# A change to a kernel

A Trainium2 kernel in raw Bass. Each change is traced through the code before it is run; then its result is given, and at the end why.

## The inputs

From the reference program:

~~~python
kernel_name = 'mk_vit_tower_cls_d1_tok_img1024_r4_1208ae'
~~~

The reference program's inputs, by name, type and shape:

~~~text
x: float32 [8, 64, 256, 4]
cls_tok: float32 [1, 1, 256]
L0_tok_Wq_w: float32 [64, 64]
L0_tok_Wq_b: float32 [64]
L0_tok_Wk_w: float32 [64, 64]
L0_tok_Wk_b: float32 [64]
L0_tok_Wv_w: float32 [64, 64]
L0_tok_Wv_b: float32 [64]
L0_tok_w_bias: float32 [256, 256]
L0_tok_out_w: float32 [256, 256]
L0_tok_out_b: float32 [256]
L0_tok_ln_g: float32 [256]
L0_tok_ln_b: float32 [256]
L0_tok_local_mask: bool [256, 256]
L0_attn_w_qkv: float32 [256, 3072]
L0_attn_reattn_w: float32 [16, 16]
L0_attn_ln_gamma: float32 [16]
L0_attn_ln_beta: float32 [16]
L0_attn_w_out: float32 [1024, 256]
L0_attn_b_out: float32 [256]
L0_ffn_w_gate: float32 [1024, 256]
L0_ffn_w_up: float32 [1024, 256]
L0_ffn_w_down: float32 [256, 1024]
~~~

## The kernel

This version passes the check below. Parts that the changes do not touch are left out, as marked.

~~~python
from contextlib import ExitStack
import concourse.bass as bass
from concourse import mybir
F32 = mybir.dt.float32
BF16 = mybir.dt.bfloat16
U8 = mybir.dt.uint8
U32 = mybir.dt.uint32
ALU = mybir.AluOpType
ACT = mybir.ActivationFunctionType
AX = mybir.AxisListType.X
P = 128
B = 8
T = 256
TT = T // P
M = 256
MC = M // P
F = 64
H = 16
DH = 64
HP = H // 2
INNER = H * DH
QG = 8
# ... lines 23 to 25 left out
AW = T + 2
CQ, ONE = P, P + 1
NMIX = TT * 2 * 2
NO = HP // 2
FI = 1024
FK = FI // P
SCALE = float(DH) ** -0.5
# ... lines 33 to 46 left out
        self.sem, self.n = sem, len(steps)
        self.order = {s: i + 1 for i, s in enumerate(steps)}
        assert len(self.order) == self.n
    def at(self, b, step):
        return b * self.n + self.order[step]
    def before(self, b, step):
        return b * self.n + self.order[step] - 1
def is_(b, n):
    return isinstance(b, int) and b == n
def build(nc, t):
    with ExitStack() as ctx:
# ... lines 58 to 61 left out
        def stage(name, steps):
            return Stage(sem(name), steps)
        ident = sb("ident", [P, P])
        ident_bf = sb("ident_bf", [P, P], BF16)
        ones = sb("ones", [P, P])
# ... lines 67 to 70 left out
        w_kv_tok = sb("w_kv_tok", [P, 2 * P])
# ... lines 72 to 83 left out
        w_mix16 = sb("w_mix16", [H, H])
# ... lines 85 to 92 left out
        xt = sb("xt", [P, MC, T])
        xr = sb("xr", [P, TT, M])
        kv = sb("kv", [P, TT, MC, 2, P])
# ... lines 96 to 101 left out
        xnv = sb("xnv", [P, MC, T])
# ... lines 103 to 123 left out
        pq = sb("pq", [H, T + 1])
        pckt = sb("pckt", [H, T + 1])
# ... lines 126 to 132 left out
        an = sb("an", [P, TT, H, AW])
        s32 = sb("s32", [P, TT, H])
# ... lines 135 to 140 left out
        kv_row = kv[0:H, :, :, :, :].rearrange("p t c a d -> p (t c a d)")
        s257, cln, cw = (kv_row[:, i * (T + 1):(i + 1) * (T + 1)] for i in range(3))
        cvar = s257
        ack = sb("ack", [H + 1, T + 1])
        v = sb("v", [P, TT, INNER])
        obias = sb("obias", [P, HP])
        ot = sb("ot", [P, HP, T + 1])
# ... lines 148 to 160 left out
        ah = sb("ah", [P, TT])
# ... lines 162 to 167 left out
        xqt = sb("xqt", [P, MC, T], BF16)
        hq = sb("hq", [P, FI], BF16)
        hqt = sb("hqt", [P, FK, P], BF16)
# ... lines 171 to 176 stand in the diff
        s_w2 = sem("s_w2")
        s_w3 = sem("s_w3")
        s_xt = sem("s_xt")
# ... lines 180 to 182 left out
        def ffn_stages(tag, tiles):
            each = range(tiles)
            x_part = ["st", "ag", "ve", "n", "am", "amc", "sx", "sxs", "cg", "cgh", "cu", "cgu", "q1", "q2"]
            h_part = ["t", "hh", "ah", "th", "s2", "s2u", "cd", "r1", "r2"]
            order = [(x, 0) for x in x_part + h_part] + [(x, tt) for tt in each[1:] for x in x_part]\
                + [("o", 0)] + [(x, tt) for tt in each[1:] for x in h_part + ["o"]]
            return dict(
                pe=stage(f"pe_{tag}", [(x, tt) for tt in each for x in ("xt", "gu", "ht", "dn")]),
                act=stage(f"act_{tag}", [(x, tt) for tt in each for x in ("xt", "tanh", "ht")]),
                dve=stage(f"dve_{tag}", order),
                pool=stage(f"pool_{tag}", [("rs", tt) for tt in each]))
        setup_dve = stage("setup_dve", [
            "qz", "ones", "nh", "er", "ack", "hbq", "wb", "rm", "rms", "ctr", "mix", "rm16", "rms16",
            "ctr16", "cst", "cag", "cve", ("abs", 0), ("abs", 1), ("abs", 2), "cn", "ct", "mean", "meanc", "wsc",
            "qc", "kc", ("ukp", 0), ("uk", 0), ("ukp", 1), ("uk", 1), ("uqp", 0), ("uq", 0), ("uqp", 1),
            ("uq", 1), "scp", "scr", "scd", "scc", "vg", "vb", "vbt", "z", "one_col"])
        setup_act = stage("setup_act", ["ew"])
# ... lines 200 to 207 stand in the diff
        pool_a = stage("pool_a", ["res", ("ekv", 0), ("ekv", 1), "rs", "g", "b", "rs2"])
        pool_h = stage("pool_h", ["hold"])
        pool_x = stage("pool_x", ["xnv"])
        pe_s = stage("pe_s", ["class", ("qk", 0)]
                     + [x for p in pairs for x in ([("qk", p + 1)] if p < HP - 1 else []) + [("s", p)]] + ["pt"])
        act_s = stage("act_s", [("q", 0)] + [x for p in pairs for x in
# ... lines 214 to 216 left out
        dve_s = stage("dve_s", ["sck", "sq", "mq", "nq", ("k", 0)]
                      + [x for p in pairs for x in
                         ([("k", p + 1)] if p < HP - 1 else []) + [("mx", p), ("nb", p)]
                         + ([("d", p // 2)] if p % 2 else [])
                         + ([(f, p // 2 - 1) for f in finish] if p and p % 2 == 0 else [])]
                      + [(f, NGRP - 1) for f in finish] + ["rq", "pq", "pckt"])
# ... lines 223 to 229 stand in the diff
                + (["qn1", "qn2", "qn3", "cn1", "cn2", "cn3", "qa", "ca"] if n == 3 else [])\
                + [(x, n) for x in ("n1", "n2", "n3", "a")] + {0: ["qv"], 1: ["cvc"]}.get(n, [])
        pe_r, act_r, dve_r = stage("pe_r", r_order), stage("act_r", sq_order), stage("dve_r", a_order)
        o_steps = [("o", it, g) for it in range(TT) for g in range(NO)]
        pe_o = stage("pe_o", o_steps[:NO] + [("out", 0)] + o_steps[NO:] + [("out", 1)])
        act_o = stage("act_o", o_steps)
        dve_o = stage("dve_o", [("ob", g) for g in range(NO)] + [("h3", 0), ("h3", 1)])
        pool_o = stage("pool_o", ["oc", "ac"])
        pe_v = stage("pe_v", [(tt, hf) for tt in range(TT) for hf in range(2)])
        act_v = stage("act_v", [(tt, hf) for tt in range(TT) for hf in range(2)])
        ff = ffn_stages("f", TT)
        fc = ffn_stages("fc", 1)
        pe_c = stage("pe_c", ["out"])
        dve_c = stage("dve_c", ["h3"])
# ... lines 244 to 247 left out
        raw = [an[:, 0, 0:8, 0:T], an[:, 0, 8:16, 0:T], an[:, 1, 0:8, 0:T]]
# ... lines 249 to 253 left out
        SETUP_SP = [
            (w_q_tok[:], t["w_q_tok"]), (w_kv_tok[:], t["w_kv_tok"]),
# ... lines 256 to 268 left out
        out_d = t["out"]
        block = ctx.enter_context(nc.Block())
        @block.sync
# ... lines 272 to 278 stand in the diff
                sp.dma_start(xr[:], t["x_tok"][b]).then_inc(s_xr, 16)
                if not is_(b, 0):
                    sp.dma_start(xt[:], t["x_t"][b]).then_inc(s_xt, 16)
            def regroup(b):
                for g in grps:
                    if g == 0:
                        if is_(b, 0):
                            sp.wait_ge(setup_pe.sem, setup_pe.at(0, "z"))
                        else:
                            sp.wait_ge(pe_r.sem, pe_r.at(b - 1, ("r", NMIX - 1)))
                    sp.wait_ge(dve_s.sem, dve_s.at(b, ("p", g)))
                    for j in range(GH):
                        for it in range(TT):
                            h = g * GH + j
                            sp.dma_start(pg[h * QG:(h + 1) * QG, it * IB:(it + 1) * IB, :],
                                         pst[:, g % 2, j, it, :]).then_inc(s_sh[g % 2], 16)
            def store(b):
                for tt in range(TT):
                    sp.wait_ge(ff["dve"].sem, ff["dve"].at(b, ("o", tt)))
                    sp.dma_start(out_d[b, 1 + tt * P:1 + (tt + 1) * P, :], h3[:, tt, :]).then_inc(s_out, 16)
            def iteration(b, do_scores, do_mixer):
                if do_scores:
# ... lines 301 to 306 left out
            sp.dma_start(xt[:], t["x_t"][0]).then_inc(s_xt, 16)
            for dst, src in SETUP_SP:
                sp.dma_start(dst, src).then_inc(s_w, 16)
# ... lines 310 to 314 left out
            with sp.Fori(1, B - 3) as b:
# ... lines 316 to 319 left out
            sp.wait_ge(fc["dve"].sem, fc["dve"].at(0, ("o", 0)))
            sp.dma_start(out_d[:, 0, :], h3[0:B, 0, :]).then_inc(s_out, 16)
            sp.wait_ge(s_out, 16 * (B * TT + 1))
        @block.tensor
        def _(pe):
# ... lines 325 to 330 stand in the diff
                    pe.wait_ge(dve_s.sem, dve_s.at(b - 1, "pckt"))
# ... lines 332 to 342 stand in the diff
                for two in range(2):
                    if two:
                        pe.wait_ge(pool_a.sem, pool_a.at(b, ("ekv", 1)))
                    for c in range(MC):
                        for st in range(TT):
                            last = mm(bank[two][:, c * T:(c + 1) * T], kv[:, st, c, two, :], ew_t[:, st, :],
                                      start=(st == 0), stop=(st == TT - 1))
                    last.then_inc(pe_a.sem, 1)
            def mixer_out(b):
                pe.wait_ge(dve_a.sem, dve_a.at(b, "y"))
                pe.wait_ge(act_a.sem, act_a.at(b, "tanh"))
                if not is_(b, 0) and not is_(b, 1):
                    pe.wait_ge(dve_o.sem, dve_o.at(b - 2, ("h3", 1)))
                for tt in range(TT):
                    for c in range(MC):
                        last = mm(bank[2][:, tt * M:(tt + 1) * M], yt[:, c, tt * P:(tt + 1) * P],
                                  tok_out_w[:, c, :], start=(c == 0), stop=(c == MC - 1))
                last.then_inc(pe_a.sem, 1)
            def mixer_turn(b):
# ... lines 362 to 368 stand in the diff
                last.then_inc(pe_a.sem, 1)
            def scores(b):
                pe.wait_ge(act_a.sem, act_a.at(b, "xt"))
# ... lines 372 to 378 stand in the diff
                                  u_q[:, c, :], start=(c == 0), stop=(c == MC - 1))
                for c in range(MC):
                    last = mm(bank[2][0:H, 64:64 + T], u_k[:, c, :], xnt[:, c, :],
                              start=(c == 0), stop=(c == MC - 1))
                last.then_inc(pe_s.sem, 1)
                def qk(p):
# ... lines 385 to 387 left out
                    elif p == 1:
# ... lines 389 to 391 left out
                    for two in range(2):
                        for c in range(MC):
                            last = mm(bank[2 * (p % 2) + two][:, 0:T],
# ... lines 395 to 397 left out
                def dots(p):
# ... lines 399 to 402 left out
                    elif not is_(b, 0):
                        pe.wait_ge(dve_r.sem, dve_r.at(b - 1, ("a", NMIX - 2 + p)))
                    for j in range(2):
                        for it in range(TT):
                            last = mm(big[p % 2][:, (j * TT + it) * T:(j * TT + it + 1) * T],
# ... lines 408 to 415 left out
            def turn_class(b):
                pe.wait_ge(dve_s.sem, dve_s.at(b, ("pck", NGRP - 1)))
                pe.wait_ge(dve_s.sem, dve_s.at(b, "sq"))
                for it in range(TT):
                    last = nc.tensor.transpose(bank[2][0:H, it * P:(it + 1) * P], pck[:, it, :], ident[:])
                last.then_inc(pe_s.sem, 1)
            def mix_class(b):
# ... lines 423 to 440 stand in the diff
                    pe.wait_ge(dve_r.sem, dve_r.at(b, ("a", n - 3)))
                elif n == 2:
                    if not is_(b, B - 1):
                        pe.wait_ge(dve_a.sem, dve_a.at(b + 1, "y"))
                elif n == 0:
                    for s in s_sh:
                        pe.wait_ge(s, 16 * GH * TT * (NGRP // 2) * (b + 1))
                    pe.wait_ge(act_s.sem, act_s.at(b, ("e", HP - 1)))
                    if not is_(b, 0):
                        pe.wait_ge(ff["dve"].sem, ff["dve"].at(b - 1, ("hh", 1)))
                for i in range(IB // 2):
                    last = mm(big[n % 3][:, i * P:(i + 1) * P],
                              pg[:, it * IB + hf * (IB // 2) + i, jt * P:(jt + 1) * P], w_mix[:],
                              start=True, stop=True)
                last.then_inc(pe_r.sem, 1)
            def values(b, tt, hf):
# ... lines 457 to 469 stand in the diff
            def attend(b, it, g):
# ... lines 471 to 478 stand in the diff
                        pe.wait_ge(act_v.sem, act_v.at(b, (1, 1)))
                    elif not is_(b, B - 1) and not is_(b, B - 2):
# ... lines 481 to 491 stand in the diff
            def project(b, it):
                pe.wait_ge(act_o.sem, act_o.at(b, ("o", it, NO - 1)))
                if it == 1 and not is_(b, B - 1):
                    pe.wait_ge(dve_s.sem, dve_s.at(b + 1, "pckt"))
                    if not is_(b, B - 2):
                        pe.wait_ge(act_a.sem, act_a.at(b + 2, "tanh"))
                dst = bank[2][:, it * M:(it + 1) * M]
                for p in range(HP):
                    mm(dst, ot[:, p, in_ot(it)], w_out[:, p, :], start=(p == 0), stop=False)
                mm(dst, ack[:, it * P:(it + 1) * P], z_cls[:], start=False, stop=True).then_inc(pe_o.sem, 1)
            def ffn(b, st, rows, tiles):
                def turn_x(tt):
                    if tt:
                        pe.wait_ge(st["dve"].sem, st["dve"].at(b, ("hh", tt - 1)))
                    elif st is fc:
                        pe.wait_ge(ff["dve"].sem, ff["dve"].at(B - 1, ("hh", 1)))
                    elif not is_(b, B - 1):
# ... lines 509 to 514 left out
                def gate_up(tt):
                    pe.wait_ge(st["act"].sem, st["act"].at(b, ("xt", tt)))
                    if st is ff and tt == 0 and is_(b, 0):
                        pe.wait_ge(setup_pool.sem, setup_pool.at(0, ("c", 2)))
                    for k, w in enumerate((w_gate, w_up)):
                        for hf in range(2):
                            for c in range(MC):
                                last = mm(big[k][0:rows, hf * 512:(hf + 1) * 512], xqt[:, c, tt * P:tt * P + rows],
                                          w[:, c, hf * 512:(hf + 1) * 512], start=(c == 0), stop=(c == MC - 1))
                    last.then_inc(st["pe"].sem, 1)
                def turn_h(tt):
# ... lines 526 to 528 left out
                    elif st is fc:
                        pe.wait_ge(ff["dve"].sem, ff["dve"].at(B - 1, ("o", 1)))
# ... lines 531 to 534 left out
                def down(tt):
                    pe.wait_ge(st["act"].sem, st["act"].at(b, ("ht", tt)))
                    for k in range(FK):
                        last = mm(bank[3][0:rows, 0:M], hqt[:, k, 0:rows], w_down[:, k, :],
# ... lines 539 to 543 left out
            mm(bank[3][:, 0:3], ones[:], w_mean[:], start=True, stop=True).then_inc(setup_pe.sem, 1)
# ... lines 545 to 549 left out
            for which in range(2):
                for hf in range(2):
                    for c in range(MC):
                        last = mm(big[which][:, hf * 512:(hf + 1) * 512], xnt[:, c, 0:P],
                                  w_qkv[:, c, which * INNER + hf * 512:which * INNER + (hf + 1) * 512],
                                  start=(c == 0), stop=(c == MC - 1))
                last.then_inc(setup_pe.sem, 1)
            for p in pairs:
                for c in range(MC):
                    last = mm(bank[2][:, p:p + 1], w_qkv[:, c, 2 * INNER + p * P:2 * INNER + (p + 1) * P],
                              xnt[:, c, 0:1], start=(c == 0), stop=(c == MC - 1))
            last.then_inc(setup_pe.sem, 1)
            pe.wait_ge(setup_dve.sem, setup_dve.at(0, "vbt"))
            for p in pairs:
# ... lines 564 to 594 stand in the diff
                attend(b, 1, 1)
                turn_h(0)
                attend(b, 1, 2)
                attend(b, 1, 3)
                project(b, 1)
                down(0)
                if do_mixer:
                    mixer_sums(b + 2)
                turn_x(1)
# ... lines 604 to 609 stand in the diff
                mixer_qkv(b)
                mixer_sums(b)
                mixer_out(b)
            mixer(0)
            mixer_turn(0)
# ... lines 615 to 620 stand in the diff
            iteration(B - 2, True, False)
            iteration(B - 1, False, False)
            pe.wait_ge(pool_o.sem, pool_o.at(B - 1, "ac"))
            for p in pairs:
                mm(bank[2][0:B, 0:M], otc[:, p, :], w_out[:, p, :], start=(p == 0), stop=False)
            mm(bank[2][0:B, 0:M], ackc[:], z_cls[:], start=False, stop=True).then_inc(pe_c.sem, 1)
# ... lines 627 to 632 left out
        def _(act):
            A = nc.scalar.activation
            def mixer_tanh(b):
                act.wait_ge(pe_a.sem, pe_a.at(b, "q"))
# ... lines 637 to 640 left out
                A(th[:], bank[2][:, :].rearrange("p (c l) -> p c l", c=MC), ACT.Tanh, bias=half_bq[:, 0:1],
                  scale=0.5).then_inc(act_a.sem, 1)
            def mixer_exp(b):
                for st in range(TT):
                    act.wait_ge(dve_a.sem, dve_a.at(b, ("kv", st)))
                    A(kv[:, st, :, 0, :], kv[:, st, :, 0, :], ACT.Exp).then_inc(act_a.sem, 1)
            def mixer_turned(b):
                act.wait_ge(pe_a.sem, pe_a.at(b, "xt"))
                if not is_(b, 0):
                    act.wait_ge(pe_s.sem, pe_s.at(b - 1, ("s", HP - 1)))
                    act.wait_ge(pool_x.sem, pool_x.at(b - 1, "xnv"))
                A(xnt[:], bank[2][:, :].rearrange("p (c l) -> p c l", c=MC), ACT.Copy).then_inc(act_a.sem, 1)
            def scores(b):
                def q(p):
                    act.wait_ge(pe_s.sem, pe_s.at(b, ("qk", p)))
                    A(qz[0:DH, p % 2, 0, :], bank[2 * (p % 2)][0:DH, 0:T], ACT.Copy)
                    A(qz[DH:P, p % 2, 1, :], bank[2 * (p % 2)][DH:P, 0:T], ACT.Copy).then_inc(act_s.sem, 1)
                q(0)
                for p in pairs:
# ... lines 660 to 665 left out
                    for j in range(2):
                        for it in range(TT):
                            h = 2 * p + j
                            last = A(pst[:, g % 2, h % GH, it, :],
                                     big[p % 2][:, (j * TT + it) * T:(j * TT + it + 1) * T], ACT.Exp,
                                     bias=nb[:, h, it:it + 1], scale=SCALE, accum_out=sums[:, h, it:it + 1])
                    last.then_inc(act_s.sem, 1)
                    if p % 2:
                        act.wait_ge(dve_s.sem, dve_s.at(b, ("d", g)))
                        hs = slice(g * GH, (g + 1) * GH)
                        A(eck[:, hs, :], dck[:, hs, :], ACT.Exp).then_inc(act_s.sem, 1)
                act.wait_ge(dve_s.sem, dve_s.at(b, "nq"))
                if not is_(b, 0):
                    act.wait_ge(pe_r.sem, pe_r.at(b - 1, "ca"))
                A(pq[:], sqc[:], ACT.Exp, bias=nq[:, 0:1], scale=SCALE, accum_out=sumq[:, 0:1]).then_inc(act_s.sem, 1)
            def mix(b, do_scores):
                nc.scalar.preload_act_table_set("natural_log_exp_and_others")
                def square(n):
                    act.wait_ge(pe_r.sem, pe_r.at(b, ("r", n)))
                    if n < 2 and not is_(b, 0):
                        act.wait_ge(ff["dve"].sem, ff["dve"].at(b - 1, ("r2", 1)))
                    A(sqb[:, n % 2, :], big[n % 3][:, :], ACT.Square, scale=0.25).then_inc(act_r.sem, 1)
                square(0)
                for n in mixes:
                    if n < NMIX - 1:
                        square(n + 1)
                    act.wait_ge(dve_r.sem, dve_r.at(b, ("v", n)))
                    A(y0[:, n % 2, :], var[:, n % 2, :], ACT.Ln, bias=eps_re[:, 0:1]).then_inc(act_r.sem, 1)
                    act.wait_ge(act_r.sem, act_r.at(b, ("ln", n)))
# ... lines 695 to 703 stand in the diff
                        act.wait_ge(act_r.sem, act_r.at(b, "qln"))
                        A(qy0[:], qln[:], ACT.Exp, scale=-0.5).then_inc(act_r.sem, 1)
                        act.wait_ge(dve_r.sem, dve_r.at(b, "cvc"))
# ... lines 707 to 723 stand in the diff
                    act.wait_ge(dve_o.sem, dve_o.at(b, ("ob", g)))
                if g == 0 and not is_(b, 0):
                    act.wait_ge(pool_o.sem, pool_o.at(b - 1, "oc"))
                    act.wait_ge(pe_o.sem, pe_o.at(b - 1, ("out", it)))
                dst = slice(0, P + 1) if it == 0 else in_ot(it)
# ... lines 729 to 742 stand in the diff
                  big0_bf[:, 0:MC * P].rearrange("p (c l) -> p c l", c=MC)[:, :, 0:rows],
                  ACT.Copy).then_inc(st["act"].sem, 1)
            def ffn_tanh(b, st, rows, tt):
                act.wait_ge(st["pe"].sem, st["pe"].at(b, ("gu", tt)))
                A(sqb[0:rows, tt, :], big[0][0:rows, :], ACT.Tanh, scale=cg_half[0:rows, tt:tt + 1])\
                    .then_inc(st["act"].sem, 1)
            def ffn_h(b, st, rows, tt):
# ... lines 750 to 752 left out
                A(hqt[:, :, 0:rows], bank3_bf[:, 0:FK * P].rearrange("p (k l) -> p k l", k=FK)[:, :, 0:rows],
                  ACT.Copy).then_inc(st["act"].sem, 1)
            def iteration(b, do_scores, do_mixer):
                mix(b, do_scores)
                if do_scores:
                    scores(b + 1)
# ... lines 759 to 766 stand in the diff
                attend(b, 1, 2)
                attend(b, 1, 3)
                ffn_x(b, ff, P, 1)
                ffn_tanh(b, ff, P, 1)
                ffn_h(b, ff, P, 1)
            for dst, src in SETUP_ACT:
                act.dma_start(dst, src).then_inc(s_w2, 16)
            for dst, src in SETUP_FFN:
# ... lines 775 to 786 stand in the diff
            iteration(B - 2, True, False)
            iteration(B - 1, False, False)
            ffn_x(0, fc, B, 0)
# ... lines 790 to 792 left out
        def _(dve):
# ... lines 794 to 815 left out
            def norm_apply(b, st, src, dst, rows, tiles, mv, rs, pool_st, pool_step):
                dve.wait_ge(pool_st.sem, pool_st.at(b, pool_step))
                r = slice(0, rows)
                for tt in tiles:
                    V.tensor_scalar(dst[r, tt, :], src[r, tt, :], mv[r, tt, 0:1], rs[r, tt:tt + 1],
                                    ALU.subtract, ALU.mult).then_inc(st.sem, 1)
            def mixer_in(b):
                if not is_(b, 0):
                    dve.wait_ge(pe_a.sem, pe_a.at(b - 1, "num"))
                for st in range(TT):
                    dve.wait_ge(pe_a.sem, pe_a.at(b, ("kv", st)))
                    V.tensor_tensor(kv[:, st, :, :, :].rearrange("p c a d -> p c (a d)"),
# ... lines 828 to 830 left out
            def mixer_y(b):
                th_f, yt_f = th[:].rearrange("p c l -> p (c l)"), yt[:].rearrange("p c l -> p (c l)")
                dve.wait_ge(pe_a.sem, pe_a.at(b, "den"))
                if not is_(b, 0):
                    dve.wait_ge(pe_a.sem, pe_a.at(b - 1, "h"))
                V.reciprocal(yt_f, bank[0][:, :]).then_inc(dve_a.sem, 1)
                dve.wait_ge(dve_a.sem, dve_a.at(b, "rd"))
                dve.wait_ge(act_a.sem, act_a.at(b, "tanh"))
# ... lines 839 to 841 left out
                dve.wait_ge(pe_a.sem, pe_a.at(b, "num"))
                V.scalar_tensor_tensor(out=yt_f, in0=th_f, scalar=0.5, in1=bank[1][:, :], op0=ALU.mult,
                                       op1=ALU.mult).then_inc(dve_a.sem, 1)
            def mixer_out(b):
                dve.wait_ge(pe_a.sem, pe_a.at(b, "h"))
# ... lines 847 to 859 left out
            def scores(b, between={}):
# ... lines 861 to 866 left out
                V.reduce_max(mq[:, 0:1], sqc[:], AX).then_inc(dve_s.sem, 1)
# ... lines 868 to 890 left out
                for p in pairs:
# ... lines 892 to 895 left out
                    V.reduce_max(mx[:, hs, :], big[p % 2][:, :].rearrange("p (h t l) -> p h t l", h=2, t=TT), AX)\
# ... lines 897 to 905 left out
                    elif p:
# ... lines 907 to 913 left out
                V.tensor_scalar(pq[:], pq[:], rq[:, 0:1], None, ALU.mult).then_inc(dve_s.sem, 1)
                dve.wait_ge(pe_s.sem, pe_s.at(b, "pt"))
                V.tensor_copy(pckt[:, 0:T], bank[2][0:H, 0:T]).then_inc(dve_s.sem, 1)
            def mix(b, do_scores):
                def variance(n):
                    dve.wait_ge(act_r.sem, act_r.at(b, ("sq", n)))
                    V.reduce_sum(var[:, n % 2, :].rearrange("p (i k) -> p i k", k=QG),
                                 sqb[:, n % 2, :].rearrange("p (i g k) -> p i k g", g=H, k=QG), AX)\
                        .then_inc(dve_r.sem, 1)
                def class_parts():
                    rsqrt_step(b, dve_r, (act_r.sem, act_r.at(b, "qex")), ("qn1", "qn2"), qvar[:], qy0[:], qw[:], qrs[:])
                    rsqrt_step(b, dve_r, (act_r.sem, act_r.at(b, "cex")), ("cn1", "cn2"), cvar, cln, cw, cw)
# ... lines 926 to 934 stand in the diff
                    if n < NMIX - 1:
                        variance(n + 1)
                    if n == 3:
                        class_parts()
                    rsqrt_step(b, dve_r, (act_r.sem, act_r.at(b, ("ex", n))), (("n1", n), ("n2", n)),
                               var[:, n % 2, :], y0[:, n % 2, :], nww[:], rstd[:])
                    dve.wait_ge(dve_r.sem, dve_r.at(b, ("n3", n)))
                    if n == 0:
                        if not is_(b, 0):
                            dve.wait_ge(pe_o.sem, pe_o.at(b - 1, ("out", 1)))
                        else:
                            dve.wait_ge(setup_pool.sem, setup_pool.at(0, ("c", 2)))
                            V.memset(an[:, :, :, ONE], 1.0).then_inc(setup_dve.sem, 1)
                    dst = an[:, jt, :, mixed(it)].rearrange("p g (k i) -> p g k i", k=QG)
                    V.tensor_tensor(dst[:, :, :, hf * 8:(hf + 1) * 8],
                                    big[n % 3][:, :].rearrange("p (i g k) -> p g k i", g=H, k=QG),
                                    rstd[:].rearrange("p (i k) -> p k i", k=QG).unsqueeze(1)
                                    .to_broadcast([P, H, QG, 8]), ALU.mult).then_inc(dve_r.sem, 1)
                    if n == 0:
                        dve.wait_ge(act_r.sem, act_r.at(b, "qs"))
                        V.reduce_sum(qvar[:], s32[:], AX).then_inc(dve_r.sem, 1)
                        if do_scores:
# ... lines 957 to 974 stand in the diff
                if it == 0:
                    dve.wait_ge(pool_h.sem, pool_h.at(b, "hold"))
                    if not is_(b, 0):
# ... lines 978 to 983 left out
            def ffn_norm(b, st, rows, tt):
                s, r, c = st["dve"], slice(0, rows), slice(tt, tt + 1)
                if st is ff and tt == 0 and not is_(b, B - 1):
                    dve.wait_ge(pe_a.sem, pe_a.at(b + 1, "xt"))
                norm_apply(b, s, h3, xf, rows, [tt], mv_f, rs_f, st["pool"], ("rs", tt))
                dve.wait_ge(s.sem, s.at(b, ("n", tt)))
                V.tensor_reduce(am[r, c], xf[r, tt, :], AX, ALU.max, apply_absolute_value=True).then_inc(s.sem, 1)
# ... lines 991 to 996 left out
            def ffn_quant(b, st, rows, tt):
# ... lines 998 to 1007 left out
                if not is_(b, 0):
                    dve.wait_ge(st["pe"].sem, st["pe"].at(b - 1, ("xt", tt)))
# ... lines 1010 to 1017 left out
            def ffn_h(b, st, rows, tt, between=None):
                s, r, c = st["dve"], slice(0, rows), slice(tt, tt + 1)
                w = sqb[r, tt, :]
                dve.wait_ge(st["act"].sem, st["act"].at(b, ("tanh", tt)))
                V.scalar_tensor_tensor(out=w, in0=w, scalar=1.0, in1=big[0][r, :], op0=ALU.add, op1=ALU.mult)\
                    .then_inc(s.sem, 1)
# ... lines 1024 to 1032 stand in the diff
                V.reciprocal(s2[r, c], hm[r, c]).then_inc(s.sem, 1)
                dve.wait_ge(s.sem, s.at(b, ("s2", tt)))
                V.tensor_scalar(s2u[r, c], s2[r, c], QMAX, cgu[r, c], ALU.mult, ALU.mult).then_inc(s.sem, 1)
                V.tensor_scalar(cd[r, c], hm[r, c], 1.0 / QMAX, w_mean[r, 2:3], ALU.mult, ALU.mult)\
# ... lines 1037 to 1048 left out
            def iteration(b, do_scores, do_mixer):
                mix(b, do_scores)
                h3_0 = dve_o.sem, dve_o.at(b, ("h3", 0))
                if do_scores:
                    scores(b + 1, {0: lambda: ffn_stats(b, ff, P, 0, h3_0), 1: lambda: ffn_norm(b, ff, P, 0),
                                   3: lambda: ffn_quant(b, ff, P, 0)})
                else:
                    ffn_x(b, ff, P, 0, h3_0)
                if do_mixer:
                    ffn_h(b, ff, P, 0, lambda: mixer_in(b + 2))
                else:
                    ffn_h(b, ff, P, 0)
                project(b, 1)
                ffn_x(b, ff, P, 1, (dve_o.sem, dve_o.at(b, ("h3", 1))))
                ffn_out(b, ff, P, 0)
                if do_mixer:
                    mixer_y(b + 2)
                ffn_h(b, ff, P, 1)
                if do_mixer:
                    mixer_out(b + 2)
                ffn_out(b, ff, P, 1)
# ... lines 1070 to 1075 left out
            then(V.memset(ones[:], 1.0))
            then(V.memset(neg_half[:], -0.5))
            then(V.memset(eps_re[:], EPS_RE))
            then(V.memset(ack[:], 1.0))
# ... lines 1080 to 1083 left out
            then(V.reduce_sum(mix_mean, mix_rep, AX))
# ... lines 1085 to 1092 left out
            then(V.reduce_sum(mix16_mean, mix16, AX))
# ... lines 1094 to 1096 left out
            then(V.tensor_scalar(w_mix16[:], mix16, mix16_mean, None, ALU.subtract))
# ... lines 1098 to 1103 left out
            for i in range(3):
                then(V.tensor_reduce(w_mean[:, i:i + 1], raw[i], mybir.AxisListType.XY, ALU.add,
                                     apply_absolute_value=True))
# ... lines 1107 to 1121 left out
            prod_h = prod.rearrange("p (h d) -> p h d", d=DH)
            for name, row, off, u in (("uk", 0, INNER, u_k), ("uq", 1, 0, u_q)):
                for c in range(MC):
# ... lines 1125 to 1129 left out
                    then(V.reduce_sum(u[:, c, :], prod_h, AX))
# ... lines 1131 to 1133 left out
            then(V.reduce_sum(s32[:, 0, :], prod_h, AX))
            done("scr")
            then(V.tensor_tensor(s32[0:H, 1, :], s32[0:H, 0, :], ident[0:H, 0:H], ALU.mult))
            done("scd")
            then(V.reduce_sum(sqc[:, T:T + 1], s32[0:H, 1, :], AX))
# ... lines 1139 to 1166 left out
        def _(pool):
            G = nc.gpsimd
            def copy_after_wait(dst, src):
                one = ones[0:src.shape[0], 0:1]
                if len(src.shape) == 3:
                    one = one.unsqueeze(1)
                return G.tensor_tensor(dst, src, one.to_broadcast(list(src.shape)), ALU.mult)
# ... lines 1174 to 1182 left out
            def mixer_values(b):
                for st in range(TT):
                    pool.wait_ge(act_a.sem, act_a.at(b, ("ek", st)))
                    G.tensor_tensor(kv[:, st, :, 1, :], kv[:, st, :, 1, :], kv[:, st, :, 0, :], ALU.mult)\
# ... lines 1187 to 1197 left out
            def copy_xn(b):
                pool.wait_ge(act_a.sem, act_a.at(b, "xt"))
                if not is_(b, 0):
                    pool.wait_ge(pe_v.sem, pe_v.at(b - 1, (TT - 1, 1)))
                copy_after_wait(xnv[:], xnt[:]).then_inc(pool_x.sem, 1)
# ... lines 1203 to 1207 left out
            def class_probability(b):
                pool.wait_ge(dve_s.sem, dve_s.at(b, "pq"))
                if not is_(b, 0):
                    pool.wait_ge(pe_r.sem, pe_r.at(b - 1, "ca"))
                copy_after_wait(pckt[:, T:T + 1], pq[:, T:T + 1]).then_inc(pool_s.sem, 1)
            def class_columns(b):
                pool.wait_ge(act_o.sem, act_o.at(b, ("o", 0, NO - 1)))
                pool.wait_ge(dve_r.sem, dve_r.at(b, "ca"))
                copy_after_wait(idle[:], neg_half[:])
                G.tensor_copy(otc[:, :, bass.ds(b, 1)], ot[:, :, CQ:CQ + 1]).then_inc(pool_o.sem, 1)
                G.tensor_copy(ackc[:, bass.ds(b, 1)], ack[:, T:T + 1]).then_inc(pool_o.sem, 1)
            def iteration(b, do_scores, do_mixer):
                if do_scores:
# ... lines 1221 to 1223 left out
                power(b, ff["pool"], ff["dve"], ve_f, rs_f, P, slice(0, 1), ("ve", 0))
                if do_scores:
# ... lines 1226 to 1229 left out
                if do_scores:
                    keep(b + 1)
                power(b, ff["pool"], ff["dve"], ve_f, rs_f, P, slice(1, 2), ("ve", 1))
# ... lines 1233 to 1237 left out
            for i, w in enumerate((w_gate, w_up, w_down)):
# ... lines 1239 to 1243 left out
                dst = w[:].rearrange("p c n -> p (c n)").rearrange("p (a m) -> p a m", m=T)
                G.tensor_scalar(dst, raw[i], 1.0, -1.0, ALU.min, ALU.max).then_inc(setup_pool.sem, 1)
# ... lines 1246 to 1261 left out
def kernel(**inputs):
# ... lines 1263 to 1276 left out
    head = np.arange(P) // DH
    arrays = {
# ... lines 1279 to 1282 left out
        "w_kv_tok": np.concatenate([two_heads(wk), two_heads(wv)], axis=1),
# ... lines 1284 to 1291 left out
        "gamma": np.repeat(x["L0_attn_ln_gamma"], DH).reshape(HP, P).T,
        "beta": np.repeat(x["L0_attn_ln_beta"], DH).reshape(HP, P).T,
# ... lines 1294 to 1310 left out
~~~

## The check

Each version is built for the chip and then run in the instruction-level simulator with its race detector on. The run must end, and the outputs must be finite and agree with the reference within bounds. A version can fail by a data race, a semaphore race, a deadlock, NaN or inf, wrong values, a read of memory that it has not written, or a refusal by the build. The simulator fills memory that was never written with NaN and refuses most reads of bytes that still belong to an earlier tile. The race detector takes semaphore waits and drains, with what follows from them, as order. Queue order serves between TensorE's matmuls and transposes, except in the row-tile case below; on another engine it does not order a compute instruction's write after an earlier compute instruction's read, whatever the distance. It also counts as data races, when nothing orders them, two engines on one PSUM bank and 32-partition quadrant, reads included; two matmuls from different row tiles of one tiling mode into one bank and quadrant; and two Pool instructions in which different Q7 cores both read or both write the same 16 partitions, the cores being counted from each operand's start partition. A wait on an engine's compute instruction covers its earlier compute instructions. Most reads of SBUF or PSUM bytes last written under another tensor's name are refused, padding included.

## Change 1, to the kernel above

~~~diff
--- before.py
+++ after.py
@@ -171,6 +171,8 @@
         big = [ctx.enter_context(nc.psum_tensor(f"big{i}", [P, 1024], F32)) for i in range(3)]
         bank = [big[2][:, 0:512], big[2][:, 512:1024]]\
             + [ctx.enter_context(nc.psum_tensor(f"bank{i}", [P, 512], F32)) for i in (2, 3)]
+        def o_bank(it, g):
+            return bank[(3, 2)[g % 2] if it == 0 else g % 2]
         bank3_bf = bank[3][:, :].bitcast(BF16)
         big0_bf = big[0][:, :].bitcast(BF16)
         s_w = sem("s_w")
@@ -200,8 +202,8 @@
         setup_pe = stage("setup_pe", ["tot", "ct", "q", "k", "v", "z"])
         setup_pool = stage("setup_pool", ["crs"] + [(x, i) for i in range(3) for x in ("r", "w", "c")])
         pairs, grps, mixes = range(HP), range(NGRP), range(NMIX)
-        pe_a = stage("pe_a", ["q", ("kv", 0), ("kv", 1), "den", "num", "h", "xt"])
-        act_a = stage("act_a", ["tanh", ("ek", 0), ("ek", 1), "xt"])
+        pe_a = stage("pe_a", [("kv", 0), ("kv", 1), "q", "den", "num", "h", "xt"])
+        act_a = stage("act_a", [("ek", 0), ("ek", 1), "tanh", "xt"])
         dve_a = stage("dve_a", [("kv", 0), ("kv", 1), "rd", "t", "y", "h1", ("st", 0), ("st", 1), ("ag", 0),
                                 ("ag", 1), "ve", ("n", 0), ("n", 1), ("st2", 0), ("st2", 1), ("ag2", 0),
                                 ("ag2", 1), "ve2", ("n2", 0), ("n2", 1)])
@@ -223,7 +225,7 @@
         pool_s = stage("pool_s", ["pcc"])
         r_order, sq_order, a_order = [], [("sq", 0)], [("v", 0)]
         for n in mixes:
-            r_order += [("r", n)] + {1: ["ca"], 2: ["cv"]}.get(n, [])
+            r_order += [("r", n)] + {2: ["ca"], 3: ["cv"]}.get(n, [])
             sq_order += ([("sq", n + 1)] if n < NMIX - 1 else []) + [("ln", n), ("ex", n)]\
                 + {0: ["qs", "cs"], 2: ["qln", "qex", "cln", "cex"]}.get(n, [])
             a_order += ([("v", n + 1)] if n < NMIX - 1 else [])\
@@ -272,7 +274,7 @@
         def _(sp):
             def load(b):
                 if not is_(b, 0):
-                    sp.wait_ge(pe_a.sem, pe_a.at(b - 1, ("kv", 1)))
+                    sp.wait_ge(pe_a.sem, pe_a.at(b - 1, "q"))
                     sp.wait_ge(dve_a.sem, dve_a.at(b - 1, "h1"))
                 else:
                     sp.wait_ge(setup_act.sem, setup_act.at(0, "ew"))
@@ -325,6 +327,11 @@
             mm = nc.tensor.matmul
             def mixer_qkv(b):
                 pe.wait_ge(s_xt, 16 * (b + 1))
+                for st in range(TT):
+                    for c in range(MC):
+                        last = mm(bank[st][:, c * T:(c + 1) * T], xt[:, c, st * P:(st + 1) * P], w_kv_tok[:],
+                                  start=True, stop=True)
+                    last.then_inc(pe_a.sem, 1)
                 if is_(b, 0):
                     pe.wait_ge(setup_dve.sem, setup_dve.at(0, "vb"))
                 else:
@@ -332,11 +339,6 @@
                 for c in range(MC):
                     last = mm(bank[2][:, c * T:(c + 1) * T], w_q_tok[:], xt[:, c, :], start=True, stop=True)
                 last.then_inc(pe_a.sem, 1)
-                for st in range(TT):
-                    for c in range(MC):
-                        last = mm(bank[st][:, c * T:(c + 1) * T], xt[:, c, st * P:(st + 1) * P], w_kv_tok[:],
-                                  start=True, stop=True)
-                    last.then_inc(pe_a.sem, 1)
             def mixer_sums(b):
                 pe.wait_ge(act_a.sem, act_a.at(b, ("ek", 1)))
                 pe.wait_ge(dve_a.sem, dve_a.at(b, ("kv", 1)))
@@ -362,7 +364,7 @@
                 for tt in range(TT):
                     pe.wait_ge(dve_a.sem, dve_a.at(b, ("n2", tt)))
                     if tt == 0 and not is_(b, 0):
-                        pe.wait_ge(dve_r.sem, dve_r.at(b - 1, "cvc"))
+                        pe.wait_ge(dve_r.sem, dve_r.at(b - 1, "ca"))
                     for c in range(MC):
                         last = nc.tensor.transpose(bank[2][:, c * T + tt * P:c * T + (tt + 1) * P],
                                                    xn[:, tt, c * P:(c + 1) * P], ident[:])
@@ -372,7 +374,6 @@
                 pe.wait_ge(dve_a.sem, dve_a.at(b, "h1"))
                 if not is_(b, 0):
                     pe.wait_ge(dve_o.sem, dve_o.at(b - 1, ("h3", 0)))
-                    pe.wait_ge(dve_r.sem, dve_r.at(b - 1, "ca"))
                 for it in range(TT):
                     for c in range(MC):
                         last = mm(bank[2][:, it * H:(it + 1) * H], xnt[:, c, it * P:(it + 1) * P],
@@ -423,18 +424,17 @@
                 pe.wait_ge(dve_s.sem, dve_s.at(b, "pckt"))
                 pe.wait_ge(pool_s.sem, pool_s.at(b, "pcc"))
                 if not is_(b, 0):
-                    pe.wait_ge(ff["dve"].sem, ff["dve"].at(b - 1, ("o", 1)))
-                for jt in range(TT):
-                    mm(bank[3][:, jt * H:(jt + 1) * H], pq[:, jt * P:(jt + 1) * P], w_mix16[:],
-                       start=True, stop=True)
-                mm(bank[3][0:H, 64:64 + T + 1], w_mix16[:], pckt[:], start=True, stop=True).then_inc(pe_r.sem, 1)
-            def class_variance(b):
-                pe.wait_ge(act_r.sem, act_r.at(b, "cs"))
-                if not is_(b, 0):
                     pe.wait_ge(dve_o.sem, dve_o.at(b - 1, ("h3", 1)))
                 if not is_(b, B - 1):
                     pe.wait_ge(dve_a.sem, dve_a.at(b + 1, "h1"))
-                mm(bank[2][:, 0:T + 1], ones[0:H, :], s257, start=True, stop=True).then_inc(pe_r.sem, 1)
+                for jt in range(TT):
+                    mm(bank[2][:, jt * H:(jt + 1) * H], pq[:, jt * P:(jt + 1) * P], w_mix16[:],
+                       start=True, stop=True)
+                mm(bank[2][0:H, 64:64 + T + 1], w_mix16[:], pckt[:], start=True, stop=True).then_inc(pe_r.sem, 1)
+            def class_variance(b):
+                pe.wait_ge(act_r.sem, act_r.at(b, "cs"))
+                pe.wait_ge(act_v.sem, act_v.at(b, (0, 0)))
+                mm(bank[3][:, 0:T + 1], ones[0:H, :], s257, start=True, stop=True).then_inc(pe_r.sem, 1)
             def mix_heads(b, n):
                 it, jt, hf = group(n)
                 if n >= 3:
@@ -457,13 +457,14 @@
                 if (tt, hf) != (0, 0):
                     before = (tt, 0) if hf else (tt - 1, 1)
                     pe.wait_ge(act_v.sem, act_v.at(b, before))
+                    if (tt, hf) == (0, 1):
+                        pe.wait_ge(dve_r.sem, dve_r.at(b, "cvc"))
                 else:
                     pe.wait_ge(pool_x.sem, pool_x.at(b, "xnv"))
-                    pe.wait_ge(dve_r.sem, dve_r.at(b, "cvc"))
-                    if not is_(b, B - 1):
-                        pe.wait_ge(act_a.sem, act_a.at(b + 1, "xt"))
+                    if not is_(b, 0):
+                        pe.wait_ge(ff["dve"].sem, ff["dve"].at(b - 1, ("o", 1)))
                 for c in range(MC):
-                    last = mm(bank[2][:, :], xnv[:, c, tt * P:(tt + 1) * P],
+                    last = mm(bank[3][:, :], xnv[:, c, tt * P:(tt + 1) * P],
                               w_qkv[:, c, 2 * INNER + hf * 512:2 * INNER + (hf + 1) * 512],
                               start=(c == 0), stop=(c == MC - 1))
                 last.then_inc(pe_v.sem, 1)
@@ -471,8 +472,7 @@
                 cols = slice(0, P + 2) if it == 0 else mixed(it)
                 n = cols.stop - cols.start
                 if g == 0:
-                    last_group = NMIX - 1 if it else max(NMIX // 2 - 1, NMIX - 3)
-                    pe.wait_ge(dve_r.sem, dve_r.at(b, ("a", last_group)))
+                    pe.wait_ge(dve_r.sem, dve_r.at(b, ("a", NMIX // 2 * (it + 1) - 1)))
                     if it == 0:
                         if is_(b, 0):
                             pe.wait_ge(setup_dve.sem, setup_dve.at(0, "one_col"))
@@ -481,11 +481,13 @@
                         pe.wait_ge(dve_a.sem, dve_a.at(b + 2, ("kv", 1)))
                 if g >= 2:
                     pe.wait_ge(act_o.sem, act_o.at(b, ("o", it, g - 2)))
+                elif (it, g) == (0, 1) and not is_(b, B - 1):
+                    pe.wait_ge(act_a.sem, act_a.at(b + 1, "xt"))
                 for q in range(2):
                     for j in range(2):
                         h = 4 * g + 2 * q + j
                         for jt in range(TT):
-                            last = mm(bank[g % 2][j * DH:(j + 1) * DH, q * T:q * T + n],
+                            last = mm(o_bank(it, g)[j * DH:(j + 1) * DH, q * T:q * T + n],
                                       v[:, jt, h * DH:(h + 1) * DH], an[:, jt, h, cols],
                                       start=(jt == 0), stop=(jt == TT - 1))
                 last.then_inc(pe_o.sem, 1)
@@ -564,31 +566,32 @@
                 mm(bank[3][0:H + 1, 0:M], vbt[:, p, :], w_out[:, p, :], start=(p == 0), stop=False)
             mm(bank[3][0:H + 1, 0:M], last_row, b_out_row, start=False, stop=True).then_inc(setup_pe.sem, 1)
             def iteration(b, do_scores, do_mixer):
-                mix_heads(b, 0)
-                mix_heads(b, 1)
+                mix_heads(b, 2)
                 mix_class(b)
-                mix_heads(b, 2)
+                values(b, 0, 0)
+                mix_heads(b, 3)
                 class_variance(b)
-                mix_heads(b, 3)
+                values(b, 0, 1)
+                mix_heads(b, 4)
+                values(b, 1, 0)
+                mix_heads(b, 5)
+                values(b, 1, 1)
                 if do_scores:
                     mixer_turn(b + 1)
-                mix_heads(b, 4)
-                values(b, 0, 0)
-                mix_heads(b, 5)
-                values(b, 0, 1)
                 mix_heads(b, 6)
-                values(b, 1, 0)
+                attend(b, 0, 0)
+                attend(b, 0, 1)
                 mix_heads(b, 7)
-                values(b, 1, 1)
-                for g in range(NO):
-                    attend(b, 0, g)
+                attend(b, 0, 2)
+                attend(b, 0, 3)
                 project(b, 0)
                 if do_scores:
                     scores(b + 1)
-                    turn_class(b + 1)
                 turn_x, gate_up, turn_h, down = ffn(b, ff, P, TT)
                 turn_x(0)
                 gate_up(0)
+                if do_scores:
+                    turn_class(b + 1)
                 if do_mixer:
                     mixer_qkv(b + 2)
                 attend(b, 1, 0)
@@ -604,6 +607,9 @@
                 gate_up(1)
                 if do_mixer:
                     mixer_out(b + 2)
+                if do_scores:
+                    mix_heads(b + 1, 0)
+                    mix_heads(b + 1, 1)
                 turn_h(1)
                 down(1)
             def mixer(b):
@@ -615,6 +621,8 @@
             scores(0)
             turn_class(0)
             mixer(1)
+            mix_heads(0, 0)
+            mix_heads(0, 1)
             iteration(0, True, True)
             with pe.Fori(1, B - 2) as b:
                 iteration(b, True, True)
@@ -695,9 +703,10 @@
                     A(y0[:, n % 2, :], y0[:, n % 2, :], ACT.Exp, scale=-0.5).then_inc(act_r.sem, 1)
                     if n == 0:
                         act.wait_ge(pe_r.sem, pe_r.at(b, "ca"))
-                        A(s32[:], bank[3][:, 0:TT * H].rearrange("p (t g) -> p t g", t=TT), ACT.Square, scale=0.25)\
+                        A(s32[:], bank[2][:, 0:TT * H].rearrange("p (t g) -> p t g", t=TT), ACT.Square, scale=0.25)\
                             .then_inc(act_r.sem, 1)
-                        A(s257, bank[3][0:H, 64:64 + T + 1], ACT.Square, scale=0.25).then_inc(act_r.sem, 1)
+                        A(s257, bank[2][0:H, 64:64 + T + 1], ACT.Square, scale=0.25).then_inc(act_r.sem, 1)
+                        values(b, 0, 0)
                     elif n == 2:
                         act.wait_ge(dve_r.sem, dve_r.at(b, "qv"))
                         A(qln[:], qvar[:], ACT.Ln, bias=eps_re[:, 0:1]).then_inc(act_r.sem, 1)
@@ -707,17 +716,19 @@
                         A(cln, cvar, ACT.Ln, bias=eps_re[0:H, 0:1]).then_inc(act_r.sem, 1)
                         act.wait_ge(act_r.sem, act_r.at(b, "cln"))
                         A(cln, cln, ACT.Exp, scale=-0.5).then_inc(act_r.sem, 1)
+                        values(b, 0, 1)
+                    elif n == 3:
+                        values(b, 1, 0)
+                    elif n == 4:
+                        values(b, 1, 1)
                         if do_scores:
                             mixer_turned(b + 1)
-                    elif n == 3:
-                        values(b, 0, 0)
-                    elif n == 4:
-                        values(b, 0, 1)
                     elif n == 5:
-                        values(b, 1, 0)
-                values(b, 1, 1)
-                for g in range(NO):
-                    attend(b, 0, g)
+                        attend(b, 0, 0)
+                    elif n == 6:
+                        attend(b, 0, 1)
+                attend(b, 0, 2)
+                attend(b, 0, 3)
             def attend(b, it, g):
                 act.wait_ge(pe_o.sem, pe_o.at(b, ("o", it, g)))
                 if it == 0:
@@ -729,14 +740,14 @@
                 n = dst.stop - dst.start
                 for q in range(2):
                     p = 2 * g + q
-                    last = A(ot[:, p, dst], bank[g % 2][:, q * T:q * T + n], ACT.Identity, bias=obias[:, p:p + 1],
+                    last = A(ot[:, p, dst], o_bank(it, g)[:, q * T:q * T + n], ACT.Identity, bias=obias[:, p:p + 1],
                              scale=gamma[:, p:p + 1])
                 last.then_inc(act_o.sem, 1)
             def values(b, tt, hf):
                 if (tt, hf) == (0, 0) and not is_(b, 0):
                     act.wait_ge(pe_o.sem, pe_o.at(b - 1, ("o", 1, NO - 1)))
                 act.wait_ge(pe_v.sem, pe_v.at(b, (tt, hf)))
-                A(v[:, tt, hf * 512:(hf + 1) * 512], bank[2][:, :], ACT.Copy).then_inc(act_v.sem, 1)
+                A(v[:, tt, hf * 512:(hf + 1) * 512], bank[3][:, :], ACT.Copy).then_inc(act_v.sem, 1)
             def ffn_x(b, st, rows, tt):
                 act.wait_ge(st["pe"].sem, st["pe"].at(b, ("xt", tt)))
                 A(xqt[:, :, tt * P:tt * P + rows],
@@ -759,8 +770,8 @@
                 ffn_x(b, ff, P, 0)
                 ffn_tanh(b, ff, P, 0)
                 if do_mixer:
+                    mixer_exp(b + 2)
                     mixer_tanh(b + 2)
-                    mixer_exp(b + 2)
                 attend(b, 1, 0)
                 attend(b, 1, 1)
                 ffn_h(b, ff, P, 0)
@@ -775,12 +786,12 @@
                 act.dma_start(dst, src).then_inc(s_w3, 16)
             act.wait_ge(setup_dve.sem, setup_dve.at(0, "wb"))
             A(ew_t[:], xr[:], ACT.Exp).then_inc(setup_act.sem, 1)
+            mixer_exp(0)
             mixer_tanh(0)
-            mixer_exp(0)
             mixer_turned(0)
             scores(0)
+            mixer_exp(1)
             mixer_tanh(1)
-            mixer_exp(1)
             iteration(0, True, True)
             with act.Fori(1, B - 2) as b:
                 iteration(b, True, True)
@@ -926,9 +937,9 @@
                     dve.wait_ge(dve_r.sem, dve_r.at(b, "cn3"))
                     if not is_(b, 0):
                         dve.wait_ge(pool_o.sem, pool_o.at(b - 1, "ac"))
-                    V.tensor_tensor(an[:, :, :, CQ], bank[3][:, 0:TT * H].rearrange("p (t g) -> p t g", t=TT),
+                    V.tensor_tensor(an[:, :, :, CQ], bank[2][:, 0:TT * H].rearrange("p (t g) -> p t g", t=TT),
                                     qrs[:].unsqueeze(2).to_broadcast([P, TT, H]), ALU.mult).then_inc(dve_r.sem, 1)
-                    V.tensor_tensor(ack[0:H, :], bank[3][0:H, 64:64 + T + 1], cw, ALU.mult).then_inc(dve_r.sem, 1)
+                    V.tensor_tensor(ack[0:H, :], bank[2][0:H, 64:64 + T + 1], cw, ALU.mult).then_inc(dve_r.sem, 1)
                 variance(0)
                 for n in mixes:
                     it, jt, hf = group(n)
@@ -957,18 +968,19 @@
                             mixer_stats(b + 1)
                     elif n == 1:
                         dve.wait_ge(pe_r.sem, pe_r.at(b, "cv"))
-                        V.tensor_copy(cvar, bank[2][0:H, 0:T + 1]).then_inc(dve_r.sem, 1)
+                        V.tensor_copy(cvar, bank[3][0:H, 0:T + 1]).then_inc(dve_r.sem, 1)
                         if do_scores:
                             mixer_norm(b + 1)
-                for g in range(NO):
-                    value_sums(b, g)
+                    elif n in (4, 5, 6):
+                        value_sums(b, n - 4)
+                value_sums(b, 3)
                 project(b, 0)
             def value_sums(b, g):
                 dve.wait_ge(pe_o.sem, pe_o.at(b, ("o", 0, g)))
                 if g == 0 and not is_(b, 0):
                     dve.wait_ge(act_o.sem, act_o.at(b - 1, ("o", 1, NO - 1)))
                 V.tensor_tensor(obias[:, 2 * g:2 * g + 2],
-                                bank[g % 2][:, :].rearrange("p (q l) -> p q l", q=2)[:, :, ONE],
+                                o_bank(0, g)[:, :].rearrange("p (q l) -> p q l", q=2)[:, :, ONE],
                                 beta[:, 2 * g:2 * g + 2], ALU.mult).then_inc(dve_o.sem, 1)
             def project(b, it):
                 dve.wait_ge(pe_o.sem, pe_o.at(b, ("out", it)))
@@ -1024,9 +1036,9 @@
                 dve.wait_ge(s.sem, s.at(b, ("t", tt)))
                 V.tensor_tensor(w, big[1][r, :], w, ALU.mult).then_inc(s.sem, 1)
                 dve.wait_ge(s.sem, s.at(b, ("hh", tt)))
-                V.tensor_reduce(ah[r, c], w, AX, ALU.max, apply_absolute_value=True).then_inc(s.sem, 1)
                 if between:
                     between()
+                V.tensor_reduce(ah[r, c], w, AX, ALU.max, apply_absolute_value=True).then_inc(s.sem, 1)
                 dve.wait_ge(s.sem, s.at(b, ("ah", tt)))
                 V.tensor_scalar(hm[r, c], ah[r, c], cgu[r, c], QEPS, ALU.mult, ALU.max).then_inc(s.sem, 1)
                 dve.wait_ge(s.sem, s.at(b, ("th", tt)))
~~~

### Trace

**Step 1. The diff in order.**
- `o_bank(it, g)`: it=0 uses bank 3 for even g and bank 2 for odd g; it=1 keeps `bank[g % 2]`, a half of `big[2]`.
- `pe_a` and `act_a` put kv and ek ahead of q and tanh; `r_order` moves `ca` behind r2 and `cv` behind r3.
- SP `load` waits on `"q"` in place of `("kv", 1)`.
- `mixer_qkv` issues kv (banks 0, 1) before q (bank 2).
- `mixer_turn` waits on `"ca"` rather than `"cvc"`; `scores` drops its `"ca"` wait.
- `mix_class` goes to bank 2, while `class_variance` and `values` go to bank 3, with new waits.
- `attend` waits on a3 or a7, and on `xt` for (0,1).
- PE iteration: values and attends are interleaved with the mixes, `turn_class` comes after `gate_up(0)`, and mixes 0 and 1 of b+1 go to the end.
- ACT and DVE follow that; in `ffn_h` the `ah` reduce comes after `between()`.

**Step 2. Do the stage counts match issue order?** PE issues r0 and r1 (end of the previous iteration, or before iteration 0), then r2, ca, r3, cv, r4 to r7. The list gives exactly r0 r1 r2 ca r3 cv r4 to r7. Iteration B-2 has `do_scores` true, so it issues r0 and r1 of B-1. `pe_a` runs xt(b+1), then kv(b+2), q, den, num, h. `act_a` runs xt(b+1), ek, ek, tanh. The prologue has exp, tanh, turned, then exp(1), tanh(1). All agree. `load` waits on q, now later than both kv steps, so every read of `xt` is covered.

**Step 3. May kv(b+2) write banks 0 and 1 without the `pckt` wait?** Their last use is `qk(6)` of scores(b+1). The copies q(6) and k(6) feed `dots(6)`; its exact waits are left out, but `dots(7)` and `gate_up(0)` follow, and the latter waits on ACT's `("xt", 0)`, issued after all of ACT's scores. Mixer(0) comes after PE's wait on `"vbt"`, which is later than the `"vb"` it used to need. The q matmul in bank 2 keeps its own wait.

**Step 4. Bank 2 chain.** `mix_class(b)` follows pt (wait `pckt`), out 1 (wait `("h3", 1)`) and mixer h (wait `"h1"` of b+1). ACT reads it for qs and cs, DVE for `ca`. DVE's `ca` comes after qex and cex, hence after ACT's reads. `mixer_turn(b+1)` then waits on `ca`. `attend(b,0,1)` waits on ACT's `xt`(b+1); for B-1 there is no turn, and `attend(b,0,0)` has already waited on a3, which DVE issues after `ca`. `attend(0,3)` waits on act_o(0,1), and `project(b,0)` waits on act_o(0,3). The `ca` wait dropped from `scores` is covered by `mixer_turn`.

**Step 5. Bank 3 chain.** `values(0,0)` waits on the FFN's `("o", 1)` of b-1. For b=0 the last use is qk(7), consumed before dots(7). `class_variance` waits on act_v(0,0); `values(0,1)` waits on `cvc`, DVE's read; later values wait on the preceding ACT copy. `attend(0,0)` waits on act_v(1,1). `attend(0,2)` waits on act_o(0,0), and ACT first waits on `("ob", g)`, so DVE's ONE-column read is finished and the two readers never share the bank.

**Step 6. Does attend need more than a3?** Groups 0 to 3 fill `mixed(0)`; a3 also covers the CQ column, since `class_parts` precedes it on DVE. Groups 4 to 7 write the other columns. The old a5 wait protected `big[2]`, so does qk(0) of scores(b+1) now overwrite group 5 before DVE reads it? `project(b,0)` waits on act_o(0,3); ACT waited there on ob 3; DVE issues `value_sums(b, 3)` after its whole loop, a7 included. A wait covers earlier instructions, so the chain reaches a5, a6 and a7.

**Step 7. Can the interleaving deadlock?**
- ACT n=0: square(1), ln, ex, ca, qs, cs, then values(0,0). PE has issued r2, ca and v(0,0) by then. The latter needs `xnv`(b); its place in the Pool order is left out.
- PE mix 3 needs a0, cv needs cs and act_v(0,0), v(0,1) needs `cvc` at DVE n=1. DVE n=1 needs sq2, and r2 is already there.
- ACT n=2: square(3), the class steps, v(0,1). PE mix 4 needs a1, v(1,0) needs act_v(0,1), mix 5 needs a2, v(1,1) needs act_v(1,0) from n=3.
- Mixer turn needs `ca` at DVE n=3, which needs sq4, and r4 is issued. Mix 6 needs a3.
- DVE n=4 waits on pe_o(0,0), which needs act_v(1,1) from ACT n=4. ACT n=4 needs sq5 and v4, both available.
- ACT n=5: square(6), v5, ln, ex, attend(0,0) on ob 0. PE attend(0,1) needs `xt`, given at ACT n=4; mix 7 needs a4.
- DVE n=6: sq7, then pe_o(0,2), which needs act_o(0,0). ob 3 needs pe_o(0,3), which needs act_o(0,1) from ACT n=6. No cycle results.

**Step 8. `turn_class` after `gate_up(0)`.** DVE stops at pt. PE reaches it through turn_x(0), which needs q2 from DVE's `between` at 3, and through ACT's ffn_x, after ACT's scores. Those wait on `nq` and on pe_r `ca`, never on pt. Part of turn_x's waits is left out. DVE then reaches mixer_in(b+2), whose kv matmuls PE issues after pt. ACT's mixer_exp precedes mixer_tanh, and q follows pckt.

**Step 9. Early mixes of b+1.** Mix 0 waits on hh(b,1), after which DVE has read `big[0]` and `big[1]`. hh(b,1) needs gate_up(1) and mixer_y(b+2), both fed by earlier PE work. The `s_sh` wait needs regroup(b+1), whose gate is r7 of b, earlier on PE. If SP stored tile 1 first there would be a cycle; the printed head `if do_scores:` does not show that, and the rest is left out. `sqb` is protected by ACT's `("r2", 1)` wait. For b=0, e7 covers the `big` reads.

**Step 10. SBUF aliases in `kv`.** ACT writes s257 after pe_r `ca`(b), later on PE than num(b+1). Before DVE's mixer_in(b+2) stands a kv matmul issued after PE waited on `ca`(b), so the reads of `cw`, `cln` and s257 are finished. `v` is rewritten only after the wait on `("o", 1, NO - 1)` of b-1. The `ah` reduce still reads `w` after hh, and `mixer_in` does not touch `sqb`.

**Step 11. Operands.** Only PSUM banks change. DVE `ca` has one PSUM input, Pool gains none, and each matmul output stays inside 512 columns: 256+130, and 64+257. The Trainium skill's PSUM page wants engines kept apart by bank and quadrant, which steps 4 to 6 show.

**Step 12. Weighing.** No fault was found. The riskiest new access is qk(0) over `big[2]` after the weaker a3 wait, closed by `pe.wait_ge(act_o.sem, act_o.at(b, ("o", it, NO - 1)))` with ob 3 behind the DVE loop. The remaining doubt is a deadlock through unprinted SP, Pool or turn_x waits. The forecast is a pass.

Verdict before the run: it passes the check (chance of passing: 87 in 100).

### Result

The version passed the check.

## Why change 1 passed

A near version failed with a data race:

~~~text
PsumBankConflict: PSUM bank conflict (core 0): Activation READ(bank2) and the earlier PE WRITE(bank2) both use PSUM bank 6, partitions 0-31, and nothing orders them: the earlier instruction is PE instruction #174 and engine Activation is only synchronized with PE instructions through #172.
Prior Instruction I-595 :  PE Matmult out=[dt.float32@bank2_set+16:[[512, 128], [1, 16]]] in=[dt.float32@w_mix16_set:[[16, 16], [1, 16]], dt.float32@pq_set+128:[[257, 16], [1, 128]]] start_tensor_calc=True stop_tensor_calc=True tile_size=(32, 128) tile_position=(0, 0) 
[cut]
~~~

From that version to this one:

~~~diff
--- before.py
+++ after.py
@@ -226,5 +226,5 @@
         r_order, sq_order, a_order = [], [("sq", 0)], [("v", 0)]
         for n in mixes:
-            r_order += [("r", n)] + {1: ["ca"], 2: ["cv"]}.get(n, [])
+            r_order += [("r", n)] + {2: ["ca"], 3: ["cv"]}.get(n, [])
             sq_order += ([("sq", n + 1)] if n < NMIX - 1 else []) + [("ln", n), ("ex", n)]\
                 + {0: ["qs", "cs"], 2: ["qln", "qex", "cln", "cex"]}.get(n, [])
~~~

Each wait value on `pe_r` comes from a step's place in its stage list, so the list must match the order in which PE issues the increments. PE now issues `mix_heads` 0 and 1 early, then `mix_heads(b, 2)`, `mix_class(b)`, `values(b, 0, 0)`, `mix_heads(b, 3)`, `class_variance(b)`. On `pe_r` this is r0, r1, r2, ca, r3, cv. The line `{2: ["ca"], 3: ["cv"]}` gives ca place 4 and cv place 6, as issued.

The near version kept `{1: ["ca"], 2: ["cv"]}`, which gives ca place 3. In block 0, ACT's `act.wait_ge(pe_r.sem, pe_r.at(b, "ca"))` was then met by the third increment, that of r2, and ACT could square `bank[2]` while the class matmuls were still in flight. The message fits: ACT is synchronized only through PE #172, while #174 reads `pq` from column 128 and writes bank2 from column 16, the `jt` = 1 matmul of `mix_class`. That #172 ends r2 is likely; its text is not printed.

The deciding rule is in the code: `at` returns a count, not a name. The PSUM skill page and the checker both forbid two engines on one bank and quadrant at once. The other bank moves keep explicit waits, such as `dve_r.at(b, "cvc")` before `values(0, 1)`.

On a chip. No chip run of this version is shown, and a pass in the simulator leaves that open.

The trace in hindsight. The forecast was right. Step 2 decided it by comparing the `pe_r` list with PE's issue order; recounted, r0 r1 r2 ca r3 cv holds. The result settles for the simulator the deadlock doubt left by steps 7 to 9, where Pool's place for `xnv`, part of `turn_x` and SP's iteration are left out. Step 3 rests on the unprinted waits of `dots(6)`, step 5 on those before `dots(7)`, and step 6 on the unprinted `group` and `mixed`. Step 12 named `qk(0)` over `big[2]` as riskiest; the near run points to the ca count of step 2 instead.

To carry over. When a change reorders instructions that increment a counted semaphore, recount each engine's issue order against the list that its wait values come from, since a stale place lets a wait pass on an earlier instruction.
